# A change to a kernel

A Trainium2 kernel in Tile for eight cores. Each change is traced through the code before it is run; then its result is given, and at the end why.

## The inputs

From the reference program:

~~~python
kernel_name = 'mk_perceiver_d1_seqx_r8_e1b402'
~~~

The reference program's inputs, by name, type and shape, before any split over the cores:

~~~text
x: bfloat16 [4, 128, 128]
ctx_1024: bfloat16 [4, 2048, 128]
fside_BxSxS2_0: bfloat16 [4, 128, 2048]
mask_Bx1x1xS2_ff0: bfloat16 [4, 1, 1, 2048]
L0_xattn_Wq: bfloat16 [4, 128, 16, 64]
L0_xattn_Wk: bfloat16 [4, 128, 16, 64]
L0_xattn_Wv: bfloat16 [4, 128, 16, 64]
L0_xattn_Wo: bfloat16 [4, 16, 64, 128]
L0_xattn_Wth: bfloat16 [4, 1, 32]
L0_xattn_bth: bfloat16 [4, 32]
L0_xattn_Wto: bfloat16 [4, 32, 1]
L0_xattn_bto: bfloat16 [4, 1]
L0_xattn_Wf1: bfloat16 [4, 128, 512]
L0_xattn_bf1: bfloat16 [4, 512]
L0_xattn_Wf2: bfloat16 [4, 512, 128]
L0_xattn_bf2: bfloat16 [4, 128]
L0_attn_Wq: bfloat16 [16, 128, 8]
L0_attn_bq: bfloat16 [16, 8]
L0_attn_Wk: bfloat16 [16, 128, 8]
L0_attn_bk: bfloat16 [16, 8]
L0_attn_Wv: bfloat16 [16, 128, 8]
L0_attn_bv: bfloat16 [16, 8]
L0_attn_Wo: bfloat16 [128, 128]
L0_attn_bo: bfloat16 [128]
L0_ffn_gate_w: bfloat16 [8, 128]
L0_ffn_w1: bfloat16 [8, 128, 512]
L0_ffn_b1: bfloat16 [8, 512]
L0_ffn_w2: bfloat16 [8, 512, 128]
L0_ffn_b2: bfloat16 [8, 128]
~~~

## The kernel

This version passes the check below. Lines that stand in the diff are not repeated here, as marked.

~~~python
import concourse.bass as bass
from concourse import mybir
BF = mybir.dt.bfloat16
F32 = mybir.dt.float32
HF = mybir.dt.float16
I32 = mybir.dt.int32
AF = mybir.ActivationFunctionType
ALU = mybir.AluOpType
AX = mybir.AxisListType
L = 4
NT = 16
# ... lines 12 to 22 stand in the diff
    shape = list(a.shape)
    shape[axis] = n
    return a.to_broadcast(shape)
def kernel(tc, ins, outs):
    nc = tc.nc
    V, S, P, T = nc.vector, nc.scalar, nc.gpsimd, nc.tensor
    out = outs[0]
    ins = {k: v[tuple(slice(None) for _ in v.shape)] for k, v in ins.items()}
    out = out[:, :, :]
    from contextlib import ExitStack
    with ExitStack() as es:
        const = es.enter_context(tc.sbuf_pool(name="const", bufs=1))
        wk = es.enter_context(tc.sbuf_pool(name="wk", bufs=2))
# ... lines 36 to 50 stand in the diff
                r = 32 * g + 8 * j
# ... lines 52 to 99 stand in the diff
        awo = const.tile([128, 128], BF, name="awo")
# ... lines 101 to 114 stand in the diff
        V.memset(ones[:], 1.0)
        idf = const.tile([128, 128], F32, name="idf")
        P.affine_select(out=idf[:], in_=ones[:], pattern=[[-1, 128]], compare_op=ALU.is_equal,
                        fill=0.0, base=0, channel_multiplier=1)
        idb = const.tile([128, 128], BF, name="idb")
        V.tensor_copy(idb[:], idf[:])
        idh = const.tile([128, 128], HF, name="idh")
        V.tensor_copy(idh[:], idf[:])
        blk4 = const.tile([128, 4], F32, name="blk4")
        V.tensor_reduce(out=blk4[:], in_=idf[:].rearrange("p (j k) -> p j k", j=4), axis=AX.X, op=ALU.add)
        hm = const.tile([128, 8], BF, name="hm")
        hmt = const.tile([128, 16], F32, name="hmt")
        V.tensor_reduce(out=hmt[:], in_=idf[:].rearrange("p (j k) -> p j k", j=16), axis=AX.X, op=ALU.add)
# ... lines 128 to 133 stand in the diff
        t_ = misc([128, 128], BF)
        T.transpose(t_[:], rows[:], idb[:])
        V.tensor_copy(pc[:], t_[:])
        def small(shape, name):
            return const.tile(shape, F32, name=name)
        w_, b_, c_ = pc[:, 0:4], pc[:, 4:8], pc[:, 8:12]
        rw = small([128, L], "rw")
        V.reciprocal(rw[:], w_)
        tau = small([128, L], "tau")
        V.scalar_tensor_tensor(out=tau[:], in0=b_, scalar=-1.0, in1=rw[:], op0=ALU.mult, op1=ALU.mult)
        V.tensor_scalar(out=tau[:], in0=tau[:], scalar1=3.0e38, scalar2=-3.0e38, op0=ALU.min, op1=ALU.max)
        gt = small([128, L], "gt")
        V.tensor_scalar(out=gt[:], in0=w_, scalar1=0.0, scalar2=None, op0=ALU.is_gt)
        lt = small([128, L], "lt")
        V.tensor_scalar(out=lt[:], in0=w_, scalar1=0.0, scalar2=None, op0=ALU.is_lt)
        sg = small([128, L], "sg")
        V.tensor_sub(out=sg[:], in0=gt[:], in1=lt[:])
        cf = small([128, 2, L], "cf")
        V.tensor_mul(out=cf[:], in0=pc[:, 0:8].rearrange("p (a l) -> p a l", a=2), in1=bc(c_, 1, 2))
        vals = small([128, 2, L], "vals")
        V.tensor_mul(out=vals[:], in0=cf[:], in1=bc(lt[:], 1, 2))
        zb = small([128, L], "zb")
        V.tensor_scalar(out=zb[:], in0=w_, scalar1=0.0, scalar2=None, op0=ALU.is_equal)
        V.tensor_mul(out=zb[:], in0=zb[:], in1=c_)
        rb = small([128, L], "rb")
        V.tensor_scalar_max(rb[:], b_, 0.0)
        V.tensor_mul(out=zb[:], in0=zb[:], in1=rb[:])
        V.tensor_add(out=vals[:, 1], in0=vals[:, 1], in1=zb[:])
        V.tensor_mul(out=cf[:], in0=cf[:], in1=bc(sg[:], 1, 2))
        chi = const.tile([128, 2, L], BF, name="chi")
        V.tensor_copy(chi[:], cf[:])
        clo = small([128, 2, L], "clo")
        V.tensor_sub(out=clo[:], in0=cf[:], in1=chi[:])
        coef = const.tile([128, L, 4, 4], BF, name="coef")
        for a in range(2):
            V.tensor_tensor(out=coef[:, :, 2 * a, :], in0=bc(chi[:, a, :], 2, 4), in1=bc(blk4[:], 1, L), op=ALU.mult)
            V.tensor_tensor(out=coef[:, :, 2 * a + 1, :], in0=bc(clo[:, a, :], 2, 4), in1=bc(blk4[:], 1, L), op=ALU.mult)
        quart = const.tile([128, 128], BF, name="quart")
        V.memset(quart[:], 0.25)
        vh = const.tile([128, 2, 8], BF, name="vh")
        V.tensor_copy(vh[:, 0], vals[:].rearrange("p a l -> p (a l)"))
        V.tensor_sub(out=vh[:, 1], in0=vals[:].rearrange("p a l -> p (a l)"), in1=vh[:, 0])
        off_ = misc([128, 8], F32)
        for a in range(2):
            T.matmul(off_[:], lhsT=quart[:], rhs=vh[:, a], start=(a == 0), stop=(a == 1))
        offs = small([128, 2, L], "offs")
        V.tensor_copy(offs[:], off_[:].rearrange("p (a l) -> p a l", a=2))
        V.tensor_add(out=offs[:, 1], in0=offs[:, 1], in1=bto[:])
        dT = const.tile([128, NT, 64], BF, name="dT")
        for i in range(0, NT, 8):
            t_ = misc([128, 8, 128], BF)
            for k in range(8):
                T.transpose(t_[:, k, :], fnat[:, (i + k) * 128:(i + k + 1) * 128], idb[:])
            V.tensor_copy(dT[:, i:i + 8, :], t_[:, :, 0:64])
        ctxT = const.tile([128, NT, 128], BF, name="ctxT")
        for i in range(0, NT, 8):
            t_ = misc([128, 8, 128], BF)
            for k in range(8):
                T.transpose(t_[:, k, :], ctxn[:, i + k, :], idb[:])
            S.copy(ctxT[:, i:i + 8, :], t_[:])
        em = const.tile([128, NT], F32, name="em")
        S.activation(em[:], pc[:, R_MASK:R_MASK + 16], AF.Exp)
# ... lines 196 to 216 stand in the diff
        V.tensor_scalar(out=okm[:, 32:48], in0=mcols, scalar1=-20.0, scalar2=None, op0=ALU.is_ge)
        V.scalar_tensor_tensor(out=okm[:, 48:64], in0=mcols, scalar=20.0, in1=okm[:, 32:48], op0=ALU.is_le, op1=ALU.mult)
        V.scalar_tensor_tensor(out=okm[:, 32:48], in0=mcols, scalar=-1000.0, in1=okm[:, 48:64], op0=ALU.is_le, op1=ALU.add)
# ... lines 220 to 233 stand in the diff
                            V.tensor_scalar(out=mk[:], in0=src, scalar1=tau[:, l:l + 1], scalar2=None, op0=ALU.is_gt)
                        for fp in range(4):
                            for i in range(4):
                                T.matmul(ps[:, 4 * c + i, :, :, 4 * hh + fp], lhsT=mk[:, fp, i * 128:(i + 1) * 128],
                                         rhs=coef[:, l], start=True, stop=True)
                        yield
                psv = ps[:].rearrange("p i c j f -> p c i (j f)")
                lo = wk.tile([128, 2, 8, 32], F32, tag="lo", name="lo", bufs=1)
                for a in range(2):
                    S.activation(lo[:, a], psv[:, 2 * a + 1], AF.Identity, bias=offs[:, a, l:l + 1])
                ab = wk.tile([128, 2, 8, 32], F32, tag="ab", name="ab", bufs=2)
                V.tensor_tensor(out=ab[:], in0=lo[:], in1=psv[:, 0:4:2], op=ALU.add)
                V.tensor_mul(out=ab[:, 0], in0=ab[:, 0], in1=dT[:, 8 * pr:8 * pr + 8, 32 * g:32 * g + 32])
                V.tensor_tensor_reduce(out=f[:, 8 * pr:8 * pr + 8, :], in0=ab[:, 0], in1=ab[:, 1], op0=ALU.add, op1=ALU.max,
                                       scale=1.0, scalar=-3.0e38, accum_out=mx[:, pr:pr + 1])
                yield
        def bias_block(l, g, E):
            f = wk.tile([128, NT, 32], F32, tag="f", name="f", bufs=2)
            mx = wk.tile([128, 3], F32, tag="mx", name="mx")
            yield from bias_f(l, g, f, mx, l > 0)
            V.tensor_max(mx[:, 2:3], mx[:, 0:1], mx[:, 1:2])
            mt = misc([128, 128], F32)
            T.transpose(mt[:], bc(mx[:, 2], 1, 128), idf[:])
# ... lines 257 to 305 stand in the diff
                T.matmul(pv[:, b // 2, (b % 2) * 129:(b % 2) * 129 + 129], lhsT=pt[:, i, b * 128:(b + 1) * 128],
                         rhs=ctxa[:, t, 0:129], start=(t == 0 and b % 2 == 0), stop=(t == NT - 1 and b % 2 == 1),
                         skip_group_check=True)
        def attend(l, g, qs, E, pv):
            for tp in range(NT // 2):
                es_ = wk.tile([128, 2, 512], HF, tag="es", name="es", bufs=3)
                for i in range(2):
                    t = 2 * tp + i
                    sp = psS.tile([128, 512], F32, tag="sp", name="sp")
                    T.matmul(sp[:], lhsT=ctxT[:, t, :], rhs=qs[:], start=True, stop=True)
                    S.activation(es_[:, i, :], sp[:], AF.Exp)
                pt = wk.tile([128, 2, 512], HF, tag="pt", name="pt", bufs=3)
                V.tensor_tensor(out=pt[:].rearrange("p i (h f) -> p i h f", f=32),
                                in0=es_[:].rearrange("p i (h f) -> p i h f", f=32),
                                in1=bc(E[:, 2 * tp:2 * tp + 2, :], 2, 16), op=ALU.mult)
                for i in range(2):
# ... lines 322 to 328 stand in the diff
            V.tensor_tensor(out=un[:].rearrange("p (a b) c -> p a b c", a=2), in0=pvv[:, :, :, 0:128],
                            in1=bc(rc.rearrange("p (a b) -> p a b", a=2), 3, 128), op=ALU.mult)
            ut = misc([128, 4, 128], HF)
            for b in range(4):
# ... lines 333 to 377 stand in the diff
                yield from bias_block(l, g, Es[l][g])
# ... lines 379 to 386 stand in the diff
            xs[g] = post(l, g, pv, xs[g], rcp[:, l, g])
            if l + 1 < L:
                qs[g] = queries(l + 1, g, xs[g])
# ... lines 390 to 417 stand in the diff
            cc.remote_dma_broadcast_einops(every[:], mT[:], remote_sem=recv, repeat="R p f -> S p R f")
            cc.wait_inc(recv, 16, acquire=[every[:]])
        pid = nc.partition_id()
        pc2 = const.tile([128, 128], F32, name="pc2")
        t_ = misc([128, 128], BF)
        T.transpose(t_[:], rows2[:], idb[:])
        V.tensor_copy(pc2[:], t_[:])
        cmw = const.tile([128, 192], F32, name="cmw")
        P.memset(cmw[:], 0.0)
        for hg in range(2):
            P.affine_select(out=cmw[64 * hg:64 * hg + 64, :], in_=cmw[64 * hg:64 * hg + 64, :], pattern=[[-1, 192]],
                            compare_op=ALU.is_ge, fill=-1e9, base=64, channel_multiplier=1)
        cm = const.tile([128, 128], BF, name="cm")
        V.tensor_copy(cm[:], cmw[:, bass.ds((1 - pid % 2) * 64, 128)])
        QS = const.tile([128, 2, 64], HF, name="QS")
        P.memset(QS[:], 0.0)
        C = const.tile([128, 2, 8, 8], HF, name="C")
# ... lines 435 to 442 stand in the diff
        isq = float(1.0 / (8.0 ** 0.5))
        for hg in range(2):
            ps_ = slice(64 * hg, 64 * hg + 64)
            V.tensor_scalar(out=QS[ps_, hg, :], in0=qp[ps_, :], scalar1=pc2[ps_, R_BQ:R_BQ + 1], scalar2=isq,
                            op0=ALU.add, op1=ALU.mult)
        kv = const.tile([128, 2, 64], HF, name="kv")
        V.tensor_copy(kv[:], every[:, bass.ds((pid // 2) * 2, 2), :])
        kvf = kv[:].rearrange("p a b -> p (a b)")
        kp = misc([128, 128], F32)
        T.matmul(kp[:], lhsT=awf[:, 1, :], rhs=kvf, start=True, stop=True)
        vp = misc([128, 128], F32)
        T.matmul(vp[:], lhsT=kvf, rhs=awf[:, 2, :], start=True, stop=True)
        kT = const.tile([128, 128], HF, name="kT")
        V.tensor_scalar_add(kT[:], kp[:], pc2[:, R_BK:R_BK + 1])
        KM = const.tile([128, 8, 128], HF, name="KM")
        V.tensor_tensor(out=KM[:], in0=bc(kT[:], 1, 8), in1=bc(hm[:], 2, 128), op=ALU.mult)
# ... lines 459 to 465 stand in the diff
            T.matmul(sc[:, a].rearrange("p (h k) -> p h k", h=4), lhsT=idb[:], rhs=bc(cm[:], 1, 4), start=False, stop=True)
        scv = sc[:].rearrange("p a (h k) -> p (a h) k", h=4)
        nm = const.tile([128, 8], F32, name="nm")
        V.tensor_reduce(out=nm[:], in_=scv, axis=AX.X, op=ALU.max)
        sd = wk.tile([128, 8, 128], F32, tag="mk", name="sd", bufs=3)
        V.tensor_tensor(out=sd[:], in0=scv, in1=bc(nm[:], 2, 128), op=ALU.subtract)
        pr = wk.tile([128, 8, 128], HF, tag="es", name="pr", bufs=3)
        S.activation(pr[:], sd[:], AF.Exp)
        pT_ = misc([128, 8, 128], HF)
        for h in range(8):
            T.transpose(pT_[:, h, :], pr[:, h, :], idh[:])
        pT = wk.tile([128, 8, 128], HF, tag="pt", name="pT", bufs=3)
        V.tensor_copy(pT[:, 0:4], pT_[:, 0:4])
        S.copy(pT[:, 4:8], pT_[:, 4:8])
        ov = misc([128, 8, 17], F32)
        for h in range(8):
            T.matmul(ov[:, h, :], lhsT=pT[:, h, :], rhs=VV[:, h, :], start=True, stop=True)
        rcs = const.tile([128, 8], F32, name="rcs")
        V.reciprocal(rcs[:], ov[:, :, 16])
        for hg in range(2):
            ps_ = slice(64 * hg, 64 * hg + 64)
# ... lines 487 to 510 stand in the diff
        V.tensor_copy(gl[:], gp[0:64, :])
        g8 = const.tile([64, 8], F32, name="g8")
        V.max(out=g8[:], in_=gl[:])
        g2 = const.tile([64, 8], F32, name="g2")
        P.memset(g2[:], -3.0e38)
        V.tensor_copy(g2[:, 0:2], g8[:, 0:2])
        gr = const.tile([64, 8], F32, name="gr")
        V.match_replace(out=gr[:], in_to_replace=g2[:], in_values=gl[:], imm_value=-3.2e38)
        ge = const.tile([64, 8], F32, name="ge")
        ng = const.tile([64, 1], F32, name="ng")
        V.tensor_scalar_mul(ng[:], g8[:, 0:1], -1.0)
        gs = const.tile([64, 1], F32, name="gs")
        S.activation(ge[:], gl[:], AF.Exp, bias=ng[:], accum_out=gs[:])
        V.reciprocal(gs[:], gs[:])
        sel = const.tile([64, 8], F32, name="sel")
        V.tensor_tensor(out=sel[:], in0=gr[:], in1=gl[:], op=ALU.not_equal)
        cw = const.tile([128, 128], F32, name="cw")
        P.memset(cw[:], 0.0)
        V.scalar_tensor_tensor(out=cw[0:64, 0:8], in0=ge[:], scalar=gs[:], in1=sel[:], op0=ALU.mult, op1=ALU.mult)
        cwh = const.tile([64, 8], F32, name="cwh")
        V.tensor_scalar_mul(cwh[:], cw[0:64, 0:8], 0.5)
        ct = misc([128, 128], F32)
        T.transpose(ct[:], cw[:], idf[:])
        cwT = const.tile([128, 128], BF, name="cwT")
        V.tensor_copy(cwT[:], ct[:])
# ... lines 536 to 547 stand in the diff
            S.activation(th[:], hb[:], AF.Tanh, scale=0.5)
            hs = wk.tile([128, 8, 128], HF, tag="hs", name="hs")
            P.memset(hs[:, :, 64:128], 0.0)
            V.scalar_tensor_tensor(out=hs[:, :, 0:64], in0=th[:], scalar=1.0, in1=hb[:], op0=ALU.add, op1=ALU.mult)
            for q in range(2):
# ... lines 553 to 559 stand in the diff
        ev2 = const.tile([64, 8, 128], BF, name="ev2")
        with tc.collective(replica_groups=[list(range(8))], shared_outs=[ev2[:]], sems=1) as cc:
            (recv,) = cc.sems
            cc.remote_dma_broadcast_einops(ev2[:], acc[:], remote_sem=recv, repeat="R p f -> S p R f")
            cc.wait_inc(recv, 16, acquire=[ev2[:]])
        nc.sync.dma_start(out=out.rearrange("b s d -> (b s) d").rearrange("(r p) f -> p r f", r=8), in_=ev2[:])
~~~

## The check

Each version is built for the chip and then run in the instruction-level simulator with its race detector on. The run must end, and the outputs must be finite and agree with the reference within bounds. A version can fail by a data race, a semaphore race, a deadlock, NaN or inf, wrong values, a read of memory that it has not written, or a refusal by the build. The simulator fills memory that was never written with NaN and refuses most reads of bytes that still belong to an earlier tile. Tile gives a tile its slot at its first write; tiles of one tag take their slots in the order in which the code first writes them, while other ready work may be reordered; a deadlock over slots is found when the kernel is built.

## Change 1, to the kernel above

~~~diff
--- before.py
+++ after.py
@@ -12,11 +12,16 @@
 G = 2
 def input_shard_spec():
     b = ("core_a", "core_b")
+    h = ("core_a", "core_b", "hbm")
     return {
         "x": (b, "hbm", None),
         "ctx_1024": (b, None, None),
         "fside_BxSxS2_0": (b, "hbm", None),
         "mask_Bx1x1xS2_ff0": (b, None, None, None),
+        "L0_xattn_Wq": (None, None, h, None),
+        "L0_xattn_Wk": (None, None, h, None),
+        "L0_xattn_Wv": (None, None, h, None),
+        "L0_xattn_Wo": (None, h, None, None),
     }
 def bc(ap, axis, n):
     a = ap.unsqueeze(axis)
@@ -36,15 +41,16 @@
         psS = es.enter_context(tc.psum_pool(name="psS", bufs=2))
         psA = es.enter_context(tc.psum_pool(name="psA", bufs=1))
         psM = es.enter_context(tc.psum_pool(name="psM", bufs=2))
-        R_BF1, R_MASK = 12, 28
-        R_BQ, R_BK, R_B1, R_GW = 0, 1, 2, 34
-        xin = const.tile([64, 128], BF, name="xin")
+        R_BF1, R_MASK, R_BF2 = 12, 28, 44
+        R_BQ, R_BK, R_B1, R_GW, R_BO = 0, 1, 2, 34, 42
+        xin = const.tile([128, 128], BF, name="xin")
         rows = const.tile([128, 128], BF, name="rows")
         rows2 = const.tile([128, 128], BF, name="rows2")
         V.memset(rows[:], 0.0)
+        V.memset(xin[:], 0.0)
         dbc = const.tile([128, G, 4, 8, 512], BF, name="dbc")
         fs = ins["fside_BxSxS2_0"]
-        fnat = wk.tile([128, 2048], BF, tag="fnat", name="fnat", bufs=1)
+        fnat = wk.tile([128, 2048], BF, tag="mk", name="fnat", bufs=3)
         V.memset(fnat[64:128, :], 0.0)
         def load_dbc(g, ch):
             for j in range(4):
@@ -52,48 +58,41 @@
                 nc.sync.dma_start(
                     out=dbc[32 * j:32 * j + 32, g, ch, :, :],
                     in_=bc(fs[0, r:r + 8, 512 * ch:512 * ch + 512], 0, 32))
-        wkn, wq, wv, wo, wf1, wf2 = [], [], [], [], [], []
-        def load_qk(l, q):
-            wkn.append(wk.tile([128, 1024], BF, tag="wkn", name="wkn"))
-            q.dma_start(out=wkn[l][:], in_=ins["L0_xattn_Wk"][l].rearrange("d n h -> d (n h)"))
-            wq.append(wk.tile([128, 1024], BF, tag="wq", name="wq"))
-            q.dma_start(out=wq[l][:], in_=ins["L0_xattn_Wq"][l].rearrange("d n h -> d (n h)"))
-        def load_rest(l, q):
-            wv.append(wk.tile([128, 1024], BF, tag="wv", name="wv"))
-            q.dma_start(out=wv[l][:], in_=ins["L0_xattn_Wv"][l].rearrange("d n h -> d (n h)"))
-            wo.append(wk.tile([128, 8, 128], BF, tag="wo", name="wo"))
-            q.dma_start(out=wo[l][:], in_=ins["L0_xattn_Wo"][l].rearrange("n h d -> (n h) d").rearrange("(c p) d -> p c d", p=128))
-            wf1.append(wk.tile([128, 512], BF, tag="wf1", name="wf1"))
-            q.dma_start(out=wf1[l][:], in_=ins["L0_xattn_Wf1"][l])
-            wf2.append(wk.tile([128, 4, 128], BF, tag="wf2", name="wf2"))
-            q.dma_start(out=wf2[l][:], in_=ins["L0_xattn_Wf2"][l].rearrange("(c p) d -> p c d", p=128))
-        nc.sync.dma_start(out=xin[:], in_=ins["x"][0, :, :])
         for i, n in enumerate(("L0_xattn_Wth", "L0_xattn_bth", "L0_xattn_Wto")):
             src = ins[n].flatten().rearrange("(l k) -> l k", l=4)
             nc.sync.dma_start(out=rows[4 * i:4 * i + 4, :].rearrange("l (j k) -> l j k", j=4),
                               in_=bc(src, 1, 4))
+        hw = wk.tile([128, 4, L, 128], BF, tag="mkp", name="hw", bufs=2)
+        for i, n in enumerate(("L0_xattn_Wq", "L0_xattn_Wk", "L0_xattn_Wv")):
+            S.dma_start(out=hw[:, i], in_=ins[n].rearrange("l d n h -> d l (n h)"))
+        S.dma_start(out=hw[:, 3], in_=ins["L0_xattn_Wo"].rearrange("l n h d -> (n h) l d"))
         nc.sync.dma_start(out=rows[R_MASK:R_MASK + 16, :],
                           in_=ins["mask_Bx1x1xS2_ff0"].flatten().rearrange("(r c) -> r c", c=128))
         nc.sync.dma_start(out=rows[R_BF1:R_BF1 + 16, :],
                           in_=ins["L0_xattn_bf1"].flatten().rearrange("(r c) -> r c", c=128))
+        nc.sync.dma_start(out=rows[R_BF2:R_BF2 + 4, :], in_=ins["L0_xattn_bf2"][:, :])
         bto = const.tile([128, L], BF, name="bto")
         nc.sync.dma_start(out=bto[:], in_=bc(ins["L0_xattn_bto"].flatten(), 0, 128))
+        S.dma_start(out=xin[0:64, :], in_=ins["x"][0, :, :])
+        load_dbc(0, 0)
         nc.sync.dma_start(out=fnat[0:64, :], in_=fs[0, :, :])
-        load_dbc(0, 0)
         load_dbc(0, 1)
-        load_qk(0, nc.sync)
+        load_dbc(0, 2)
+        load_dbc(0, 3)
         ctxn = const.tile([128, NT, 128], BF, name="ctxn")
         nc.sync.dma_start(out=ctxn[:], in_=ins["ctx_1024"][0].rearrange("(i p) d -> p i d", p=128))
-        load_dbc(0, 2)
-        load_dbc(0, 3)
-        load_rest(0, nc.sync)
-        for ch in range(4):
-            load_dbc(1, ch)
-        bf2 = const.tile([64, L, 128], BF, name="bf2")
-        nc.sync.dma_start(out=bf2[:], in_=bc(ins["L0_xattn_bf2"][:, :], 0, 64))
+        wf1 = const.tile([128, L, 512], BF, name="wf1")
+        wf2 = const.tile([128, L, 4, 128], BF, name="wf2")
+        def load_ffn(l):
+            nc.sync.dma_start(out=wf1[:, l], in_=ins["L0_xattn_Wf1"][l])
+            nc.sync.dma_start(out=wf2[:, l], in_=ins["L0_xattn_Wf2"][l].rearrange("(c p) d -> p c d", p=128))
+        load_dbc(1, 0)
+        load_dbc(1, 1)
+        load_ffn(0)
+        load_dbc(1, 2)
+        load_dbc(1, 3)
         for l in range(1, L):
-            load_qk(l, nc.sync)
-            load_rest(l, nc.sync)
+            load_ffn(l)
         aw = const.tile([128, 3, 16, 8], BF, name="aw")
         for i, n in enumerate(("L0_attn_Wq", "L0_attn_Wk", "L0_attn_Wv")):
             nc.sync.dma_start(out=aw[:, i], in_=ins[n].rearrange("h d k -> d h k"))
@@ -101,14 +100,13 @@
         nc.sync.dma_start(out=awo[:], in_=ins["L0_attn_Wo"][:, :])
         abv = const.tile([128, 128], BF, name="abv")
         nc.sync.dma_start(out=abv[:], in_=bc(ins["L0_attn_bv"].flatten(), 0, 128))
-        abo = const.tile([64, 128], BF, name="abo")
-        nc.sync.dma_start(out=abo[:], in_=bc(ins["L0_attn_bo"].flatten(), 0, 64))
         eb2 = const.tile([128, 128], BF, name="eb2")
         P.memset(eb2[:], 0.0)
         P.memset(rows2[:], 0.0)
         nc.sync.dma_start(out=eb2[0:8, :], in_=ins["L0_ffn_b2"][:, :])
         nc.sync.dma_start(out=rows2[R_BQ:R_BQ + 1, :], in_=ins["L0_attn_bq"].flatten().unsqueeze(0))
         nc.sync.dma_start(out=rows2[R_BK:R_BK + 1, :], in_=ins["L0_attn_bk"].flatten().unsqueeze(0))
+        nc.sync.dma_start(out=rows2[R_BO:R_BO + 1, :], in_=ins["L0_attn_bo"].flatten().unsqueeze(0))
         nc.sync.dma_start(out=rows2[R_B1:R_B1 + 32, :], in_=ins["L0_ffn_b1"].flatten().rearrange("(r c) -> r c", c=128))
         nc.sync.dma_start(out=rows2[R_GW:R_GW + 8, :], in_=ins["L0_ffn_gate_w"][:, :])
         ones = const.tile([128, 128], F32, name="ones")
@@ -128,6 +126,13 @@
         V.tensor_add(out=hm[:], in0=hmt[:, 0:8], in1=hmt[:, 8:16])
         selI = const.tile([128, 64], HF, name="selI")
         V.tensor_add(out=selI[:], in0=idf[:, 0:64], in1=idf[:, 64:128])
+        half = const.tile([128, 2, 64], F32, name="half")
+        V.memset(half[:, 0], 0.5)
+        V.memset(half[:, 1], -0.5)
+        mean = const.tile([128, 128], F32, name="mean")
+        V.memset(mean[:], 1.0 / 128)
+        cen = const.tile([128, 128], F32, name="cen")
+        V.tensor_sub(out=cen[:], in0=idf[:], in1=mean[:])
         def misc(shape, dt):
             return psM.tile(shape, dt, tag="misc", name="misc")
         pc = const.tile([128, 128], F32, name="pc")
@@ -196,21 +201,44 @@
         ctxa = const.tile([128, NT, 130], BF, name="ctxa")
         V.tensor_tensor(out=ctxa[:, :, 0:128], in0=ctxn[:], in1=bc(em[:], 2, 128), op=ALU.mult)
         V.tensor_copy(ctxa[:, :, 128], em[:])
-        wkT = {}
-        def prep_wk(l):
-            t_ = misc([128, 8, 128], BF)
-            for k in range(8):
-                T.transpose(t_[:, k, :], wkn[l][:, k * 128:(k + 1) * 128], idb[:])
-            wkT[l] = wk.tile([128, 8, 128], BF, tag="wkT", name="wkT")
-            S.copy(wkT[l][:], t_[:])
-        xnp = [const.tile([128, 128], HF, name=f"xnp{g}") for g in range(G)]
-        q2 = [const.tile([128, 8, 2, 32], HF, name=f"q2{g}") for g in range(G)]
-        oTp = [const.tile([128, 8, 128], HF, name=f"oTp{g}") for g in range(G)]
-        hTp = [const.tile([128, 4, 128], HF, name=f"hTp{g}") for g in range(G)]
-        for g in range(G):
-            for t in (xnp[g], q2[g], oTp[g], hTp[g]):
-                P.memset(t[:], 0.0)
-        xfin = [const.tile([64, 128], F32, name=f"xfin{g}") for g in range(G)]
+        fw = const.tile([128, L, 8, 2, 2, 128], HF, name="fw")
+        hT3 = wk.tile([128, 3, L, 128], BF, tag="mkp", name="hT3", bufs=2)
+        fm = [wk.tile([128, 2, 2, 128], HF, tag="un" if l < 2 else "uT", name="fm") for l in range(L)]
+        for i in range(3):
+            t_ = misc([128, L, 128], BF)
+            for l in range(L):
+                T.transpose(t_[:, l], hw[:, i, l], idb[:])
+            S.copy(hT3[:, i], t_[:])
+        for l in range(L):
+            t_ = misc([128, 2, 2, 128], F32)
+            for a in range(2):
+                r = slice(64 * a, 64 * a + 64)
+                T.matmul(t_[:, 0, a], lhsT=hT3[r, 0, l], rhs=hT3[r, 1, l], start=True, stop=True)
+                T.matmul(t_[:, 1, a], lhsT=hT3[r, 2, l], rhs=hw[r, 3, l], start=True, stop=True)
+            S.mul(fm[l][:, 0], t_[:, 0], 0.125)
+            S.copy(fm[l][:, 1], t_[:, 1])
+        with tc.collective(replica_groups=[list(range(8))], shared_outs=[fw[:]], sems=L) as cc:
+            fwr = [fw[:, l].rearrange("p r a h c -> p r (a h c)") for l in range(L)]
+            for l in range(L):
+                cc.remote_dma_broadcast_einops(fwr[l], fm[l][:].rearrange("p a h c -> p (a h c)"),
+                                               remote_sem=cc.sems[l], repeat="R p f -> S p R f")
+            for l in range(L):
+                cc.wait_inc(cc.sems[l], 16, acquire=[fwr[l]])
+        xT = const.tile([128, 64], F32, name="xT")
+        t_ = misc([128, 128], BF)
+        T.transpose(t_[:], xin[:], idb[:])
+        V.tensor_copy(xT[:], t_[:, 0:64])
+        bf1b = const.tile([128, 16], BF, name="bf1b")
+        V.tensor_copy(bf1b[:], pc[:, R_BF1:R_BF1 + 16])
+        nb1 = const.tile([128, 16], F32, name="nb1")
+        V.tensor_scalar_mul(nb1[:], pc[:, R_BF1:R_BF1 + 16], -1.0)
+        c2 = const.tile([128, L], F32, name="c2")
+        def prep_c2(l):
+            t_ = misc([128, 1], F32)
+            for c in range(4):
+                T.matmul(t_[:], lhsT=wf2[:, l, c], rhs=bf1b[:, 4 * l + c:4 * l + c + 1], start=(c == 0), stop=(c == 3))
+            V.tensor_add(out=c2[:, l:l + 1], in0=t_[:], in1=pc[:, R_BF2 + l:R_BF2 + l + 1])
+        xfin = const.tile([128, 64], F32, name="xfin")
         rcp = const.tile([128, L, G, 4], F32, name="rcp")
         okm = const.tile([128, 80], F32, name="okm")
         mcols = pc[:, R_MASK:R_MASK + 16]
@@ -220,14 +248,14 @@
         mneg = const.tile([128, L, G], F32, name="mneg")
         def bias_f(l, g, f, mx, pool):
             for pr in range(2):
-                ps = psA.tile([128, 8, 4, 4, 8], F32, tag="big", name="mlp", bufs=2)
+                ps = psA.tile([128, 8, 4, 4, 8], F32, tag="mlp", name="mlp")
                 for c in range(2):
                     for hh in range(2):
                         src = dbc[:, g, 2 * pr + c, 4 * hh:4 * hh + 4, :]
                         if pool and c == 1 and hh == 1:
                             mk = wk.tile([128, 4, 512], BF, tag="mkp", name="mkp", bufs=2)
-                            for a in range(2):
-                                P.tensor_scalar(out=mk[:, 2 * a:2 * a + 2], in0=src[:, 2 * a:2 * a + 2],
+                            for a in range(4):
+                                P.tensor_scalar(out=mk[:, a], in0=src[:, a],
                                                 scalar1=tau[:, l:l + 1], scalar2=None, op0=ALU.is_gt)
                         else:
                             mk = wk.tile([128, 4, 512], BF, tag="mk", name="mk", bufs=3)
@@ -257,49 +285,32 @@
             V.tensor_reduce(out=mneg[:, l, g:g + 1], in_=mt[:], axis=AX.X, op=ALU.max, negate=True)
             S.activation(E[:], f[:], AF.Exp, bias=mneg[:, l, g:g + 1])
             yield
-        def norm_stats(src, rs, kind):
-            st = wk.tile([128, 6], F32, tag="st", name="st", bufs=4)
-            mv = wk.tile([128, 2], F32, tag="mv", name="mv", bufs=4)
-            yy = wk.tile([128, 4], F32, tag="yy", name="yy", bufs=4)
-            V.bn_stats(out=st[rs, :], in_=src)
-            V.bn_aggr(out=mv[rs, :], in_=st[rs, :])
-            v, y, t, y2 = mv[rs, 1:2], yy[rs, 0:1], yy[rs, 1:2], yy[rs, 2:3]
-            V.tensor_scalar(out=v, in0=v, scalar1=1e-5 if kind == "ln" else 1e-30, scalar2=None, op0=ALU.add)
-            V.tensor_scalar(out=y.bitcast(I32), in0=v.bitcast(I32), scalar1=-0.5, scalar2=1597463007.0, op0=ALU.mult, op1=ALU.add)
-            V.scalar_tensor_tensor(out=t, in0=y, scalar=y, in1=v, op0=ALU.mult, op1=ALU.mult)
-            V.scalar_tensor_tensor(out=y2, in0=t, scalar=3.0, in1=y, op0=ALU.subtract, op1=ALU.mult)
-            V.scalar_tensor_tensor(out=t, in0=y2, scalar=y2, in1=v, op0=ALU.mult, op1=ALU.mult)
-            V.scalar_tensor_tensor(out=y, in0=t, scalar=12.0, in1=y2, op0=ALU.subtract, op1=ALU.mult)
-            r = yy[rs, 3:4]
-            if kind == "ln":
-                V.tensor_scalar_mul(r, y, 0.0625)
-            else:
-                V.tensor_mul(out=t, in0=y, in1=v)
-                V.tensor_scalar(out=t, in0=t, scalar1=0.0625, scalar2=1e-6, op0=ALU.mult, op1=ALU.add)
-                V.reciprocal(r, t)
-            return mv[rs, 0:1], r
-        def norm_T(x, g, rs):
-            m, r = norm_stats(x[rs, :], rs, "n")
-            V.tensor_scalar(out=xnp[g][rs, :], in0=x[rs, :], scalar1=m, scalar2=r, op0=ALU.subtract, op1=ALU.mult)
-            t_ = misc([128, 128], HF)
-            T.transpose(t_[:], xnp[g][:], idh[:])
-            xt = wk.tile([128, 32], HF, tag=f"xt{g}", name="xt")
-            V.tensor_copy(xt[:], t_[:, rs])
-            return xt
+        def norm(x, kind, *dsts):
+            n = x.shape[-1]
+            pp = misc([128, 2, 64], F32)
+            T.matmul(pp[:, 0, 0:n], lhsT=cen[:], rhs=x, start=True, stop=True)
+            sq = wk.tile([128, 64], F32, tag="sq", name="sq")
+            S.activation(sq[:, 0:n], pp[:, 0, 0:n], AF.Square)
+            T.matmul(pp[:, 1, 0:n], lhsT=mean[:], rhs=sq[:, 0:n], start=True, stop=True)
+            v = wk.tile([128, 64], F32, tag="nv", name="nv")
+            r = wk.tile([128, 64], F32, tag="nr", name="nr")
+            V.tensor_scalar_add(v[:, 0:n], pp[:, 1, 0:n], 1e-5 if kind == "ln" else 0.0)
+            P.tensor_tensor(out=r[:, 0:n], in0=v[:, 0:n], in1=half[:, 1 if kind == "ln" else 0, 0:n], op=ALU.pow)
+            if kind == "n":
+                V.tensor_scalar_add(r[:, 0:n], r[:, 0:n], 1e-6)
+                V.reciprocal(r[:, 0:n], r[:, 0:n])
+            for d in dsts:
+                V.tensor_tensor(out=d, in0=pp[:, 0, 0:n], in1=r[:, 0:n], op=ALU.mult)
+        def head(l, k, h):
+            return fw[:, l, h // 2, k, h % 2]
         def queries(l, g, x):
-            rs = slice(32 * g, 32 * g + 32)
-            xt = norm_T(x, g, rs)
-            qp = misc([128, 8, 32], F32)
-            for p in range(8):
-                T.matmul(qp[:, p, :], lhsT=wq[l][:, p * 128:(p + 1) * 128], rhs=xt[:], start=True, stop=True)
-            V.tensor_scalar_mul(q2[g][0:64, :, 0, :], qp[0:64], 0.125)
-            S.mul(q2[g][64:128, :, 1, :], qp[64:128], 0.125)
-            qq = misc([128, 512], F32)
-            for p in range(8):
-                T.matmul(qq[:, p * 64:(p + 1) * 64], lhsT=wkT[l][:, p, :], rhs=q2[g][:, p].rearrange("d o f -> d (o f)"),
-                         start=True, stop=True)
+            xn = wk.tile([128, 32], HF, tag=f"xn{g}", name="xn")
+            norm(x, "n", xn[:])
+            qq = misc([128, 16, 32], F32)
+            for h in range(16):
+                T.matmul(qq[:, h], lhsT=head(l, 0, h), rhs=xn[:], start=True, stop=True)
             qs = wk.tile([128, 512], HF, tag=f"qs{g}", name="qs")
-            S.copy(qs[:], qq[:])
+            S.copy(qs[:], qq[:].rearrange("p h f -> p (h f)"))
             return qs
         def pv_step(pv, pt, i, t):
             for b in range(4):
@@ -322,7 +333,6 @@
                     pv_step(pv, pt, i, 2 * tp + i)
                 yield
         def post(l, g, pv, x, rc):
-            rs = slice(32 * g, 32 * g + 32)
             pvv = pv[:, :, 0:258].rearrange("p a (b c) -> p a b c", b=2)
             V.reciprocal(rc.rearrange("p (a b) -> p a b", a=2), pvv[:, :, :, 128])
             un = wk.tile([128, 4, 128], HF, tag="un", name="un")
@@ -333,45 +343,35 @@
                 T.transpose(ut[:, b, :], un[:, b, :], idh[:])
             uT = wk.tile([128, 512], HF, tag="uT", name="uT")
             S.copy(uT[:], ut[:].rearrange("p b c -> p (b c)"))
-            op = misc([128, 8, 64], F32)
-            for p in range(8):
-                T.matmul(op[:, p, :], lhsT=wv[l][:, p * 128:(p + 1) * 128], rhs=uT[:, p * 64:(p + 1) * 64], start=True, stop=True)
-            V.tensor_copy(oTp[g][0:64, :, rs], op[0:64, :, 0:32])
-            S.copy(oTp[g][64:128, :, rs], op[64:128, :, 32:64])
-            yp = misc([128, 128], F32)
-            for p in range(8):
-                T.matmul(yp[:], lhsT=oTp[g][:, p, :], rhs=wo[l][:, p, :], start=(p == 0), stop=(p == 7))
-            x1 = wk.tile([64, 128], F32, tag=f"x{g}", name="x1", bufs=3)
-            V.tensor_add(out=x1[rs, :], in0=x[rs, :], in1=yp[rs, :])
-            xt = norm_T(x1, g, rs)
-            xb = wk.tile([64, 128], F32, tag=f"xb{g}", name="xb")
-            P.tensor_add(out=xb[rs, :], in0=x1[rs, :], in1=bf2[rs, l, :])
+            yp = misc([128, 32], F32)
+            for h in range(16):
+                T.matmul(yp[:], lhsT=head(l, 1, h), rhs=uT[:, 32 * h:32 * h + 32], start=(h == 0), stop=(h == 15))
+            x1 = wk.tile([128, 32], F32, tag=f"x{g}", name="x1", bufs=3)
+            V.tensor_add(out=x1[:], in0=x, in1=yp[:])
+            xn = wk.tile([128, 32], HF, tag=f"xn{g}", name="xn")
+            norm(x1[:], "n", xn[:])
             hp = misc([128, 4, 32], F32)
             for c in range(4):
-                T.matmul(hp[:, c, :], lhsT=wf1[l][:, c * 128:(c + 1) * 128], rhs=xt[:], start=True, stop=True)
-            hb = wk.tile([128, 4, 32], F32, tag="hb", name="hb")
-            V.tensor_tensor(out=hb[:], in0=hp[:], in1=bc(pc[:, R_BF1 + 4 * l:R_BF1 + 4 * l + 4], 2, 32), op=ALU.add)
-            V.tensor_scalar_max(hTp[g][:, :, rs], hb[:], 0.0)
-            yp = misc([128, 128], F32)
+                T.matmul(hp[:, c, :], lhsT=wf1[:, l, c * 128:(c + 1) * 128], rhs=xn[:], start=True, stop=True)
+            hT = wk.tile([128, 4, 32], HF, tag=f"hT{g}", name="hT")
+            V.tensor_tensor(out=hT[:], in0=hp[:], in1=bc(nb1[:, 4 * l:4 * l + 4], 2, 32), op=ALU.max)
+            yp = misc([128, 32], F32)
             for c in range(4):
-                T.matmul(yp[:], lhsT=hTp[g][:, c, :], rhs=wf2[l][:, c, :], start=(c == 0), stop=(c == 3))
-            x2 = xfin[g] if l == L - 1 else wk.tile([64, 128], F32, tag=f"x{g}", name="x2", bufs=3)
-            V.tensor_add(out=x2[rs, :], in0=xb[rs, :], in1=yp[rs, :])
+                T.matmul(yp[:], lhsT=wf2[:, l, c], rhs=hT[:, c], start=(c == 0), stop=(c == 3))
+            if l == L - 1:
+                x2 = xfin[:, 32 * g:32 * g + 32]
+            else:
+                x2 = wk.tile([128, 32], F32, tag=f"x{g}", name="x2", bufs=3)[:]
+            V.scalar_tensor_tensor(out=x2, in0=yp[:], scalar=c2[:, l:l + 1], in1=x1[:], op0=ALU.add, op1=ALU.add)
             return x2
-        def first_norm(g):
-            rs = slice(32 * g, 32 * g + 32)
-            x0 = wk.tile([64, 128], F32, tag=f"x{g}", name="x0", bufs=3)
-            m, r = norm_stats(xin[rs, :], rs, "ln")
-            V.tensor_scalar(out=x0[rs, :], in0=xin[rs, :], scalar1=m, scalar2=r, op0=ALU.subtract, op1=ALU.mult)
-            return x0
+        x0 = const.tile([128, 64], F32, name="x0")
+        norm(xT[:], "ln", x0[:])
         Es = [[wk.tile([128, NT, 32], BF, tag="E", name="E", bufs=8) for g in range(G)] for l in range(L)]
-        xs, qs = [], []
         for _ in bias_block(0, 0, Es[0][0]):
             pass
-        prep_wk(0)
-        for g in range(G):
-            xs.append(first_norm(g))
-            qs.append(queries(0, g, xs[g]))
+        prep_c2(0)
+        xs = [x0[:, 32 * g:32 * g + 32] for g in range(G)]
+        qs = [queries(0, g, xs[g]) for g in range(G)]
         blocks = [(l, g) for l in range(L) for g in range(G)]
         def fills():
             for l, g in blocks[1:]:
@@ -379,8 +379,8 @@
         fill = fills()
         for n, (l, g) in enumerate(blocks):
             if g == 0 and l + 1 < L:
-                prep_wk(l + 1)
-            pv = psA.tile([128, 2, 512], F32, tag="big", name="pv", bufs=2)
+                prep_c2(l + 1)
+            pv = psA.tile([128, 2, 512], F32, tag="pv", name="pv")
             for k, _ in enumerate(attend(l, g, qs[g], Es[l][g], pv)):
                 for _ in range(2 if n == 0 or k < 3 else 1):
                     next(fill, None)
@@ -390,28 +390,20 @@
         for _ in fill:
             pass
         ew1, ew2 = [], []
-        for e2, tg in enumerate(("wkn", "wq", "wv", "wo")):
-            t = wk.tile([128, 2, 512], BF, tag=tg, name="ew1")
-            nc.sync.dma_start(out=t[:], in_=ins["L0_ffn_w1"][2 * e2:2 * e2 + 2].rearrange("e d f -> d e f"))
+        for i in range(2):
+            t = wk.tile([128, 4, 512], BF, tag="mk", name="ew1", bufs=3)
+            nc.sync.dma_start(out=t[:], in_=ins["L0_ffn_w1"][4 * i:4 * i + 4].rearrange("e d f -> d e f"))
             ew1.append(t)
-        for e2, tg in enumerate(("wkn", "wq", "wv", "wo")):
-            t = wk.tile([128, 2, 4, 128], BF, tag=tg, name="ew2")
-            for q in range(2):
-                nc.sync.dma_start(out=t[:, q], in_=ins["L0_ffn_w2"][2 * e2 + q].rearrange("(c p) d -> p c d", p=128))
+        for i in range(2):
+            t = wk.tile([128, 4, 4, 128], BF, tag="mkp", name="ew2", bufs=2)
+            for q in range(4):
+                nc.sync.dma_start(out=t[:, q], in_=ins["L0_ffn_w2"][4 * i + q].rearrange("(c p) d -> p c d", p=128))
             ew2.append(t)
-        x1 = const.tile([64, 128], F32, name="x1f")
         mT = const.tile([128, 64], HF, name="mT")
-        for g in range(G):
-            rs = slice(32 * g, 32 * g + 32)
-            m, r = norm_stats(xfin[g][rs, :], rs, "n")
-            xo = wk.tile([64, 128], F32, tag=f"xb{g}", name="xo")
-            V.tensor_scalar(out=xo[rs, :], in0=xfin[g][rs, :], scalar1=m, scalar2=r, op0=ALU.subtract, op1=ALU.mult)
-            V.tensor_add(out=x1[rs, :], in0=xo[rs, :], in1=xin[rs, :])
-            m, r = norm_stats(x1[rs, :], rs, "ln")
-            V.tensor_scalar(out=xnp[g][rs, :], in0=x1[rs, :], scalar1=m, scalar2=r, op0=ALU.subtract, op1=ALU.mult)
-            t_ = misc([128, 128], HF)
-            T.transpose(t_[:], xnp[g][:], idh[:])
-            V.tensor_copy(mT[:, rs], t_[:, rs])
+        x1 = const.tile([128, 64], F32, name="x1f")
+        norm(xfin[:], "n", x1[:])
+        V.tensor_add(out=x1[:], in0=x1[:], in1=xT[:])
+        norm(x1[:], "ln", mT[:])
         every = const.tile([128, 8, 64], HF, name="every")
         with tc.collective(replica_groups=[list(range(8))], shared_outs=[every[:]], sems=1) as cc:
             (recv,) = cc.sems
@@ -435,8 +427,8 @@
         P.memset(C[:], 0.0)
         VV = const.tile([128, 8, 17], HF, name="VV")
         P.memset(VV[:], 1.0)
-        xa = const.tile([64, 128], F32, name="xa")
-        P.tensor_add(out=xa[:], in0=x1[:], in1=abo[:])
+        xa = const.tile([128, 64], F32, name="xa")
+        V.tensor_scalar_add(xa[:], x1[:], pc2[:, R_BO:R_BO + 1])
         awf = aw[:].rearrange("p a h k -> p a (h k)")
         qp = misc([128, 64], F32)
         T.matmul(qp[:], lhsT=awf[:, 0, :], rhs=mT[:], start=True, stop=True)
@@ -459,7 +451,7 @@
         V.tensor_tensor(out=VV[:, :, 0:16].rearrange("p h (g k) -> p g h k", g=2),
                         in0=vp[:].rearrange("p (g h k) -> p g h k", g=2, h=8),
                         in1=abv[:].rearrange("p (g h k) -> p g h k", g=2, h=8), op=ALU.add)
-        sc = psA.tile([128, 2, 512], F32, tag="big", name="sc", bufs=2)
+        sc = psA.tile([128, 2, 512], F32, tag="pv", name="sc")
         for a in range(2):
             T.matmul(sc[:, a], lhsT=QS[:].rearrange("p a b -> p (a b)"), rhs=KM[:, 4 * a:4 * a + 4, :].rearrange("p h k -> p (h k)"),
                      start=True, stop=False)
@@ -487,24 +479,20 @@
             V.tensor_tensor(out=C[ps_, hg], in0=ov[ps_, :, 8 * hg:8 * hg + 8], in1=bc(rcs[ps_, :], 2, 8), op=ALU.mult)
         cT = misc([128, 64], F32)
         T.matmul(cT[:], lhsT=C[:].rearrange("p a h k -> p (a h k)"), rhs=selI[:], start=True, stop=True)
-        cTs = const.tile([128, 128], HF, name="cTs")
-        P.memset(cTs[:], 0.0)
-        V.tensor_copy(cTs[:, 0:64], cT[:])
-        ap_ = misc([128, 128], F32)
-        T.matmul(ap_[:], lhsT=cTs[:], rhs=awo[:], start=True, stop=True)
-        x2 = const.tile([64, 128], F32, name="x2f")
-        V.tensor_add(out=x2[:], in0=xa[:], in1=ap_[0:64, :])
-        rs = slice(0, 64)
-        m, r = norm_stats(x2[:], rs, "ln")
-        xm = const.tile([128, 128], F32, name="xm")
-        P.memset(xm[:], 0.0)
-        V.tensor_scalar(out=xm[0:64, :], in0=x2[:], scalar1=m, scalar2=r, op0=ALU.subtract, op1=ALU.mult)
-        mt = misc([128, 128], F32)
-        T.transpose(mt[:], xm[:], idf[:])
+        cTs = const.tile([128, 64], HF, name="cTs")
+        V.tensor_copy(cTs[:], cT[:])
+        ap_ = misc([128, 64], F32)
+        T.matmul(ap_[:], lhsT=awo[:], rhs=cTs[:], start=True, stop=True)
+        x2 = const.tile([128, 64], F32, name="x2f")
+        V.tensor_add(out=x2[:], in0=xa[:], in1=ap_[:])
+        xmb = const.tile([128, 64], HF, name="xmb")
         xmT = const.tile([128, 128], F32, name="xmT")
-        xmb = const.tile([128, 64], HF, name="xmb")
-        V.tensor_copy(xmb[:], mt[:, 0:64])
-        S.copy(xmT[:], mt[:])
+        P.memset(xmT[:], 0.0)
+        norm(x2[:], "ln", xmb[:], xmT[:, 0:64])
+        x2r = const.tile([64, 128], F32, name="x2r")
+        t_ = misc([64, 128], F32)
+        T.transpose(t_[:], x2[:], idf[:])
+        S.copy(x2r[:], t_[:])
         gp = misc([128, 8], F32)
         T.matmul(gp[:], lhsT=xmT[:], rhs=pc2[:, R_GW:R_GW + 8], start=True, stop=True)
         gl = const.tile([64, 8], F32, name="gl")
@@ -536,12 +524,12 @@
         bp = misc([128, 128], F32)
         T.matmul(bp[:], lhsT=cwT[:], rhs=eb2[:], start=True, stop=True)
         acc = wk.tile([64, 128], F32, tag="acc", name="acc")
-        V.tensor_add(out=acc[:], in0=x2[:], in1=bp[0:64, :])
+        V.tensor_add(out=acc[:], in0=x2r[:], in1=bp[0:64, :])
         for e2 in range(4):
             hp = psS.tile([128, 8, 64], F32, tag="sp", name="hp")
             for k in range(8):
                 e, c = 2 * e2 + k // 4, k % 4
-                T.matmul(hp[:, k, :], lhsT=ew1[e2][:, e % 2, c * 128:(c + 1) * 128], rhs=xmb[:], start=True, stop=True)
+                T.matmul(hp[:, k, :], lhsT=ew1[e // 4][:, e % 4, c * 128:(c + 1) * 128], rhs=xmb[:], start=True, stop=True)
             hb = wk.tile([128, 8, 64], F32, tag="es", name="hb2", bufs=3)
             V.tensor_tensor(out=hb[:], in0=hp[:], in1=bc(pc2[:, R_B1 + 8 * e2:R_B1 + 8 * e2 + 8], 2, 64), op=ALU.add)
             th = wk.tile([128, 8, 64], F32, tag="pt", name="th", bufs=3)
@@ -553,7 +541,7 @@
                 e = 2 * e2 + q
                 yp = misc([128, 128], F32)
                 for c in range(4):
-                    T.matmul(yp[:], lhsT=hs[:, 4 * q + c, :], rhs=ew2[e2][:, e % 2, c, :], start=(c == 0), stop=(c == 3))
+                    T.matmul(yp[:], lhsT=hs[:, 4 * q + c, :], rhs=ew2[e // 4][:, e % 4, c, :], start=(c == 0), stop=(c == 3))
                 a2 = wk.tile([64, 128], BF if e == 7 else F32, tag="accf" if e == 7 else "acc", name="acc2")
                 V.scalar_tensor_tensor(out=a2[:], in0=yp[0:64, :], scalar=cwh[:, e:e + 1], in1=acc[:], op0=ALU.mult, op1=ALU.add)
                 acc = a2
~~~

### Trace

1. Hunks in order.
 - Shard spec: the Wq, Wk, Wv head axis and Wo axis 1 are split eight ways.
 - `xin` becomes [128,128] with a memset. `fnat` moves to tag `mk`. New rows are `R_BF2`=44 and `R_BO`=42.
 - Loads: per-layer weights go. `hw` (tag `mkp`), `wf1` and `wf2` (const) come, with reordered DMAs. `abo` becomes a row of `rows2`.
 - New constants: `half`, `mean`, `cen`.
 - `prep_wk` and the padded `xnp`, `q2`, `oTp`, `hTp` go. `fw`, `hT3`, `fm`, a collective with four semaphores, `xT`, `nb1` and `c2` come.
 - PSUM: tag `big` (bufs 2) splits into `mlp` and `pv` (bufs 1).
 - `norm_stats` becomes `norm`, working feature-major with matmuls.
 - `queries` and `post` use fused matrices; activations are [128,32].
 - Tail: `ew1` and `ew2` become two tiles each under `mk` and `mkp`; `x1`, `xa`, `x2`, `cTs` are transposed; `x2r` is new.

2. Shapes of the shards. With 16 heads over eight cores, `"l d n h -> d l (n h)"` gives 2·64=128 columns, which fits `hw[:, i]` at [128,4,128]. The later `(pid // 2) * 2` selects a batch's pair of cores, so the core number has the hbm half as its minor digit, matching `("core_a", "core_b", "hbm")`. Rank r then holds heads 2r and 2r+1, and `head` reads `fw[:, l, h // 2, k, h % 2]`. This agrees.

3. Row positions. Could the new rows overlap? `rows`: 0–11, 12–27, 28–43, then 44–47. `rows2`: 0, 1, 2–33, 34–41, then 42. All are disjoint, and both tiles are zeroed first.

4. Tag slots. `mkp` has two slots: `hw` takes one, `hT3` the other. The first `mkp` mask is written only for l>0; it waits for the last read of `hw`, the product matmuls, which precede every attention block. No cycle. `mk` has three: `fnat` is last read by the `dT` transposes, before any mask. In the tail two `ew1` tiles leave one slot for `sd`. `fm` uses two `un` and two `uT` slots at 4·128·2=1024 bytes, the same size as `un` and `uT`; the collective reads them before `post` writes there. Closed by sizes and code order.

5. PSUM room. `mlp` is 8·4·4·8·4=4096 bytes, two banks; `pv` is 2·512·4, two banks; `psS` two, `psM` two. That is eight of eight. The next `pv` is first written after `post` has read the old one, so one slot per tag does not block.

6. The fusion arithmetic. `hT3[r, 0, l]` is [64 head channels, 128 model channels], so `lhsT.T @ rhs` yields Wq·Wkᵀ as [d_q, d_c]. With it as lhsT and `xn` as rhs the result is [d_c, 32], what `ctxT` expects. The second product is Wv·Wo as [d_c, d_out], used in `post` with `uT[:, 32 * h:32 * h + 32]`. Values are consistent.

7. How those products sit in PSUM. `t_ = misc([128, 2, 2, 128], F32)` is 2·2·128·4=2048 bytes, exactly one bank. The loop is `r = slice(64 * a, 64 * a + 64)`. For l=0, a=0 two matmuls contract over partitions 0–63, writing bytes 0–511 (`t_[:, 0, 0]`) and 1024–1535 (`t_[:, 1, 0]`). For a=1 two contract over partitions 64–127, writing 512–1023 and 1536–2047. Operands starting at partition 64 put the second pair in another row tile of the array; both pairs write all four quadrants of the same bank.

8. Does anything order the a=0 pair against the a=1 pair? The Trainium skill's PSUM page says different row tiles may not access one PSUM bank at the same time, and that software must synchronise them; its TensorE page says matmuls in different row groups run concurrently, starting a few ns apart. In-order completion therefore does not separate the accesses. Tile gives two TensorE instructions queue order only, which does not suffice across row tiles. No engine reads `t_` between a=0 and a=1; `S.mul(fm[l][:, 0], t_[:, 0], 0.125)` comes after all four. No wait falls between them. This is a bank conflict, recurring at l=1, 2 and 3.

9. Could the old code have had the same form? The removed `q2`, `oTp` and `xnp` were zero-padded to 128 partitions, so their contractions covered all rows. The kept `QS`, `KM` and `C` matmuls also use full 128 partitions. The half-height contraction is new here.

10. `first_mm` in that bank: each of the four groups is `start=True, stop=True`, so clearing bits loses no partial sum. That side closes.

11. `norm`: `pp` is one bank half used. The first matmul is read by `S.activation(... AF.Square)`, the second writes columns 64 on, and data of the first survives because a start clears only bits. `V.tensor_tensor` has one PSUM input. `P.tensor_tensor` reads `v` and `half`, both SBUF, so GpSimd stays out of PSUM. Whether its `pow` is accepted, the Trainium skill does not say.

12. The ReLU rewrite: max(z, −b)+b, with `c2` holding Wf2ᵀ·b plus bf2, equals the old expression. `prep_c2(l + 1)` runs before layer l+1 needs it. The x chain through `x0`, `xs`, `x1`, `xfin` is written before each read.

13. Space: `fw` adds 4·8·2·2·128·2=32768 bytes, while the removed weight slots, `wkT`, padded tiles and `fnat` give back about as much. The total is not formed here.

14. Weighing. The only fault found is the pair of row tiles writing one bank in the `fm` product loop, certain in the code for every layer and early in the run. The GpSimd `pow` is an open but weaker point. The forecast is that the race detector reports a PSUM bank conflict between the a=0 and a=1 matmuls.

Verdict before the run: it fails with a data race (chance of passing: 14 in 100).

### Result

The version failed with a data race.

~~~text
concourse.bass_interp.WorkerRaceCondition: Worker process crashed during simulation: 1 (exit code 1), 2 (exit code 1), 3 (exit code 1), 4 (exit code 1), 5 (exit code 1), 6 (exit code 1), 7 (exit code 1), 8 (exit code 1)
Worker 1 raised bass_rust.PsumBankConflict: PSUM bank conflict (core 0): PE WRITE(misc_334) and the earlier PE WRITE(misc_334) both use PSUM bank 7, partitions 0-31, and nothing orders them: the earlier instruction is PE instruction #354 and engine PE is only synchronized with PE instructions through #350. PSUM collision: two Tensor Engine matmuls from different row tiles (stationary operands at SBUF partitions 0 and 64, tiling mode 64x128) write the same PSUM bank quadrant (partitions 0-127 and 0-127) without ordering. The PE array runs different row tiles of one tiling mode concurrently; on  [cut]
Prior Instruction I-336 :  PE Matmult out=[dt.float32@misc_334_set+256:[[512, 128], [1, 128]]] in=[dt.bfloat16@hw_120_set+1536:[[2048, 64], [1, 128]], dt.bfloat16@hT3_311_set+1024:[[1536, 64], [1, 128]]] start_tensor_calc=True stop_tensor_calc=True tile_size=(64, 128) tile_position=(0, 0) ldweights=False  layer=timed_kernel
Current Instruction I-337 :  PE Matmult out=[dt.float32@misc_334_set+128:[[512, 128], [1, 128]]] in=[dt.bfloat16@hT3_311_set+98816:[[1536, 64], [1, 128]], dt.bfloat16@hT3_311_set+98304:[[1536, 64], [1, 128]]] start_tensor_calc=True stop_tensor_calc=True tile_size=(64, 128) tile_position=(64, 0) ldweights=False  layer=timed_kernel
Prior Instruction Traceback:
File "kernel.py", line 217, in kernel
T.matmul(t_[:, 1, a], lhsT=hT3[r, 2, l], rhs=hw[r, 3, l], start=True, stop=True)
~~~

## Trying a fix

Steps 7 and 8 found this fault. Message instruction I-336 is `t_[:, 1, a]` with a=0, tile_position (0, 0); I-337 is `t_[:, 0, a]` with a=1, tile_position (64, 0). Both write misc_334, bank 7. Each half needs its own `misc` tile.

~~~diff
--- before.py
+++ after.py
@@ -211,11 +211,11 @@
             S.copy(hT3[:, i], t_[:])
         for l in range(L):
-            t_ = misc([128, 2, 2, 128], F32)
             for a in range(2):
                 r = slice(64 * a, 64 * a + 64)
-                T.matmul(t_[:, 0, a], lhsT=hT3[r, 0, l], rhs=hT3[r, 1, l], start=True, stop=True)
-                T.matmul(t_[:, 1, a], lhsT=hT3[r, 2, l], rhs=hw[r, 3, l], start=True, stop=True)
-            S.mul(fm[l][:, 0], t_[:, 0], 0.125)
-            S.copy(fm[l][:, 1], t_[:, 1])
+                t_ = misc([128, 2, 128], F32)
+                T.matmul(t_[:, 0], lhsT=hT3[r, 0, l], rhs=hT3[r, 1, l], start=True, stop=True)
+                T.matmul(t_[:, 1], lhsT=hT3[r, 2, l], rhs=hw[r, 3, l], start=True, stop=True)
+                S.mul(fm[l][:, 0, a], t_[:, 0], 0.125)
+                S.copy(fm[l][:, 1, a], t_[:, 1])
         with tc.collective(replica_groups=[list(range(8))], shared_outs=[fw[:]], sems=L) as cc:
             fwr = [fw[:, l].rearrange("p r a h c -> p r (a h c)") for l in range(L)]
~~~

Each `misc` tile now receives writes from one row tile only, and its bank is reused only after both ScalarE reads have finished. The eight tiles alternate over the same two slots, so PSUM use does not grow and no slot cycle arises. The fault struck early, so the GpSimd `pow`, the new collective and the fused rounding remain unproven; they carry most of the risk. Chance of passing: 73 in 100.

The patched version passed the check.

The run confirms the cause: with one `misc` tile per row half the conflict is gone and nothing behind it fails, though the patched version was not run on a chip. It cures the fault. Each layer now fills both `misc` slots, so the next layer's products wait for this layer's ScalarE reads, and ScalarE gets four smaller copies in place of two. Zero-padding the halves to full height, as the removed `q2` did, would also serve.

## Why change 1 failed

The deciding rule stands in the message and in the Trainium skill's PSUM page: different row tiles of one tiling mode must not write one bank quadrant unordered, and disjoint columns do not help. Before the change no printed matmul contracted over only half the partitions, so queue order was enough. A chip would be harmed too: the PSUM page measured error 1004 at four or more fp32 columns, and these write 128 (this kernel not run on a chip).

The trace in hindsight. Steps 7 and 8 decided it.

Three side remarks are false. Step 1's `cTs` is not transposed: before and after it holds `cT[:]` as it stands, and it only loses its 64 padding columns and moves from `lhsT` to `rhs`. Step 11's "`pp` is one bank half used": 2·64·4 = 512 bytes, a quarter of 2048. Step 9's "zero-padded to 128 partitions" fails for `oTp`: its writes to `[0:64]` and `[64:128]` fill all partitions, and the zeros are the columns outside `rs`. Full-height contraction still holds.

The patched version keeps the GpSimd `pow` that step 11 left open, so the check accepts it, and the space that step 13 left unsummed fits.

To carry over. When a change slices a matmul's contraction so that it lands in different row tiles (here at partitions 0 and 64), check whether matmuls from two of them write one PSUM bank and quadrant with no wait between them. Disjoint columns and queue order do not separate row tiles of one tiling mode; give each row tile its own PSUM tile, put a wait between the writes, or contract over the full height with zero padding.
